# A change to a kernel

A Trainium2 kernel in raw Bass for eight cores. Each change is traced through the code before it is run; then its result is given, and at the end why.

## The inputs

From the reference program:

~~~python
kernel_name = 'mk_adaln_ffn_d2_seqx_r4_e9cbd0'
~~~

The reference program's inputs, by name, type and shape, before any split over the cores:

~~~text
x: float32 [64, 64, 1024]
cond_128: float32 [64, 128]
fside_S_0: float32 [64]
L0_cond_W0: float32 [128, 128]
L0_cond_b0: float32 [128]
L0_cond_W1: float32 [128, 128]
L0_cond_b1: float32 [128]
L0_cond_W2: float32 [128, 8]
L0_cond_b2: float32 [8]
L0_cond_weight: float32 [8, 64, 64, 1]
L0_cond_bias_k: float32 [8, 64]
L0_ffn_A: float32 [64, 16, 1024]
L0_ffn_B: float32 [64, 1024, 16]
L0_ffn_Wr: float32 [64, 1024]
L1_cond_weight: float32 [64, 16, 9]
L1_cond_c_weight: float32 [64, 128]
L1_ffn_qw: int32 [1024, 1024]
L1_ffn_sw: float32 []
L1_ffn_bias: float32 [1024]
~~~

## The kernel

This version passes the check below. Parts that the changes do not touch are left out, as marked.

~~~python
import numpy as np
import concourse.bass as bass
from concourse import mybir
from contextlib import ExitStack
NCORES = 8
def adaln_ffn_core(nc, x, xa, mlp, rowvec, mixk, wr, a1, an, b, q, conv_taps, sw, bias, out):
    f32, f32r, bf16, i32 = mybir.dt.float32, mybir.dt.float32r, mybir.dt.bfloat16, mybir.dt.int32
    ALU, ACT, AX = mybir.AluOpType, mybir.ActivationFunctionType, mybir.AxisListType
    P = 128
    T, _, L = x.shape
    NG, CG = 4, 16
    C = NG * CG
    BT = P // C
    NB = BT * T
    NK = rowvec.shape[1] // T - C // T
    ROWS = T * P
    E = HID = P
    LC = L // P
    KX = wr.shape[1] // LC
    JC = an.shape[0]
    R = JC * P // KX
    D = NO = L
    HALF = 512
    KH = JC // 2
    SCALING = 32.0 / R
    LOWEST = -3.4028234663852886e38
    PH = P // CG
    M = L // PH
    PAD = 4
    NQ = 2
    OG = C // NG
    assert M == P and PH * OG == P and BT == 2 and NB * C == ROWS == HALF and D == 2 * HALF and JC * P == 2 * HALF
    EMB, W0, B0, W1, B1, W2 = 0, NB, NB + HID, NB + HID + 1, NB + 2 * HID + 1, NB + 2 * HID + 2
    B2, FSIDE = 0, T * NK
    WK = 0
    CW = WK + C * NK
    OWN = CW + C
    DIAG = OWN + BT
    BIAS_K = DIAG + NK
    MIXK = BIAS_K + P
    with ExitStack() as ctx:
        base = -(-nc.sbuf_base // 64) * 64
        SIZE = {f32: 4, f32r: 4, i32: 4, bf16: 2}
        free = [base]
        def sb(name, shape, dt=f32, at=free):
            size = SIZE[dt]
            for n in shape[1:]:
                size *= n
            here = at[0]
            at[0] += -(-size // 32) * 32
            return nc.alloc_sbuf_tensor_at(name, shape, dt, offset=here)
        xb_at = [free[0]]
        xb = sb("xb", [P, T, L])
        xb_end = free[0]
        NRAW = 4
# ... lines 56 to 81 left out
        NLATE = 3
# ... lines 83 to 122 left out
        agg_w = sb("agg_w", [P, T, P], f32, xb_at)
        prod = sb("prod", [P, 2, C, NK], f32, xb_at)
        assert xb_at[0] <= xb_end
        bias_hi = sb("bias_hi", [P, T, P], f32r, stage_at)
        ones_r = sb("ones_r", [P, P], f32r, stage_at)
        assert stage_at[0] <= stage_end
        mlp_sb = sb("mlp_sb", [P, NB + 2 * HID + 2 + NK], f32, early_at)
        mixk_sb = sb("mixk_sb", [P, MIXK], f32, early_at)
        rowvec_sb = sb("rowvec_sb", [1, T * NK + C], f32, early_at)
        h_mlp = sb("h_mlp", [HID, 2, NB], f32, early_at)
        h_own = sb("h_own", [HID, T, P], f32, early_at)
        ones = sb("ones", [P, P], f32, early_at)
        l_max = sb("l_max", [P, T], f32, early_at)
        l_sum = sb("l_sum", [P, T], f32, early_at)
        l_inv = sb("l_inv", [P, T], f32, early_at)
        l_exp = sb("l_exp", [P, T, NK], f32, early_at)
        att = sb("att", [P, T, NK], f32, early_at)
        att_diag = sb("att_diag", [P, T, NK], f32, early_at)
        att_own = sb("att_own", [P, T], f32, early_at)
        agg_sum = sb("agg_sum", [P, 2, C], f32, early_at)
        rsw = sb("rsw", [P, KX], f32, early_at)
        warm = sb("warm", [P, 1], f32, early_at)
        assert early_at[0] <= b_hi_end
        s_pre = sb("s_pre", [P, T, KX], f32, early2_at)
        s_all = sb("s_all", [P, T, KX], f32, early2_at)
        best = sb("best", [P, T, 2, 8], f32, early2_at)
        e_sum = sb("e_sum", [P, T], f32, early2_at)
        e_inv = sb("e_inv", [P, T], f32, early2_at)
        gates = sb("gates", [P, T, P // KX, KX], f32, early2_at)
        stack2 = sb("stack2", [P, KX], f32, early2_at)
        ctx_own = sb("ctx_own", [NB, C], f32, early2_at)
        filler = sb("filler", [P, HALF], bf16, early2_at)
        assert early2_at[0] <= b_lo_end
        s_cut = prod[:, 0, :, :].rearrange("p c k -> p (c k)")[:, 0:T * KX].rearrange("p (t k) -> p t k", k=KX)
        s_rest = prod[:, 1, :, :].rearrange("p c k -> p (c k)")[:, 0:T * KX].rearrange("p (t k) -> p t k", k=KX)
        s_exp = prod[:, 0, :, :].rearrange("p c k -> p (c k)")[:, T * KX:2 * T * KX].rearrange("p (t k) -> p t k", k=KX)
        ctx_rows = nc.dram_tensor("ctx_rows", [NB, C], f32, kind="Internal").ap()
        x1_phases = nc.dram_tensor("x1_phases", [T, PH, P, M], f32, kind="Internal").ap()
        ps = ctx.enter_context(nc.psum_tensor("ps", [P, 8, HALF], f32))
        P0 = (0, 1, 2, 3)
        SC_T, SMALL, AGG_B = 4, 5, 7
        MLP, LOGITS, CTX = 0, 2 * NB, 2 * NB + T * NK
        P1 = (6, 7, 0, 1)
        S_PRE, SC, G_T = 0, T * KX, 6
        MIX = ((2, 3, 4, 5), (6, 7, 0, 1), (6, 7, 0, 1), (6, 7, 0, 1))
        X1 = (2, 3)
        Z = (4, 6)
        Y = (0, 1)
        def sem(name):
            return ctx.enter_context(nc.semaphore(name))
        mlp_in, rowvec_in, mixk_in = sem("mlp_in"), sem("rowvec_in"), sem("mixk_in")
        x_in = [sem(f"x_in{t}") for t in range(T)]
        wr_in, taps_in, bias_in = sem("wr_in"), sem("taps_in"), sem("bias_in")
        raw_in = [sem(f"raw_in{i}") for i in range(len(slots))]
        zeroed, consts, stack_sb, filler_sb = sem("zeroed"), sem("consts"), sem("stack_sb"), sem("filler_sb")
        hid_ps, hid_sb, h_own_sb, logits_ps = sem("hid_ps"), sem("hid_sb"), sem("h_own_sb"), sem("logits_ps")
        soft, soft_exp, att_sb, att_own_sb = sem("soft"), sem("soft_exp"), sem("att_sb"), sem("att_own_sb")
        x_hi_sb, x_lo_sb, x_bf_sb = sem("x_hi_sb"), sem("x_lo_sb"), sem("x_bf_sb")
        a0_hi_sb, a1_hi_sb, a0_lo_sb, a1_lo_sb = sem("a0_hi_sb"), sem("a1_hi_sb"), sem("a0_lo_sb"), sem("a1_lo_sb")
        step_ps, p_ps, p_hi_sb, p_lo_sb = sem("step_ps"), sem("p_ps"), sem("p_hi_sb"), sem("p_lo_sb")
        mix_step, agg_w_sb, agg_hi_sb, agg_lo_sb = sem("mix_step"), sem("agg_w_sb"), sem("agg_hi_sb"), sem("agg_lo_sb")
        agg_bf_sb = sem("agg_bf_sb")
        ones_r_sb, bias_hi_sb, bias_lo_sb = sem("ones_r_sb"), sem("bias_hi_sb"), sem("bias_lo_sb")
        bias_terms_sb, agg_b_ps, agg_b_sb = sem("bias_terms_sb"), sem("agg_b_ps"), sem("agg_b_sb")
        ctx_ps, ctx_sb, ctx_out, ctx_in = sem("ctx_ps"), sem("ctx_sb"), sem("ctx_out"), sem("ctx_in")
        wr_hi_sb, wr_lo_sb, rsw_sb, rs_sb = sem("wr_hi_sb"), sem("wr_lo_sb"), sem("rsw_sb"), sem("rs_sb")
        sc_t_ps, sc_t_sb, s_pre_ps, s_pre_sb, sc_ps = (sem("sc_t_ps"), sem("sc_t_sb"), sem("s_pre_ps"), sem("s_pre_sb"),
                                                       sem("sc_ps"))
# ... lines 191 to 203 left out
        LOADS = [(("xa", 0), 4), (("xa", 1), 5), (("xa", 2), 6), (("xa", 3), 7), (("xa", 4), 8), (("xa", 5), 9),
                 (("xa", 6), 10), (("xa", 7), 0), (("a1", 0), 1), (("a1", 1), 2), (("a1", 2), 3), (("a1", 3), 4),
                 (("an", 0), 5), (("an", 1), 6), (("an", 2), 7), (("an", 3), 8),
                 (("an", 4), 0), (("an", 5), 1), (("an", 6), 2), (("an", 7), 3)]
# ... lines 208 to 210 left out
        ORDER = [load for load, _ in LOADS]
        SLOT = dict(LOADS)
        SOURCE = {"xa": xa, "a1": a1, "an": an, "b": b, "q": q}
        def users(which, n):
            place = ORDER.index((which, n))
            return [load for load in ORDER[:place] if SLOT[load] == SLOT[which, n]]
        def raw_of(which, n):
            return slots[SLOT[which, n]]
        def raw_arrived(which, n):
            return raw_in[SLOT[which, n]], 16 * (len(users(which, n)) + 1)
        def a_lo_of(c):
            return a_lo[:, c, :]
        def a1_raw(c):
            return raw_of("a1", c // 2)[:, c % 2 * HALF:(c % 2 + 1) * HALF]
        def pair(t, half):
            at = MIX[t][2 * half]
            return ps[:, at:at + 2, :].rearrange("p k n -> p (k n)").rearrange("p (c u n) -> p c u n", u=2, n=P)
        block = ctx.enter_context(nc.Block())
        @block.sync
        def _(sp):
            def raw_free(which, n):
                if which == "xa":
                    sp.wait_ge(x_lo_sb, n + 1)
                    sp.wait_ge(a0_lo_sb, n + 1)
                elif which == "a1":
                    sp.wait_ge(a1_lo_sb, 2 * n + 2)
                elif which == "an":
                    sp.wait_ge(rs_sb, n + 1)
                elif which == "b":
                    sp.wait_ge(b_lo_sb, n + 1)
                else:
                    sp.wait_ge(q_sb, n + 1)
            def load(which, n):
                if users(which, n):
                    raw_free(*users(which, n)[-1])
                slot = SLOT[which, n]
                dst = slots[slot][:, :]
                sp.dma_start(dst.bitcast(i32) if which == "q" else dst, SOURCE[which][n, :, :]).then_inc(raw_in[slot], 16)
            sp.dma_start(mlp_sb[:, :], mlp).then_inc(mlp_in, 16)
            load("xa", 0)
            sp.dma_start(rowvec_sb[:, :], rowvec).then_inc(rowvec_in, 16)
            load("xa", 1)
            load("xa", 2)
            sp.dma_start(mixk_sb[:, :], mixk).then_inc(mixk_in, 16)
            load("xa", 3)
            load("xa", 4)
            sp.dma_start(wr_raw[:, :, :].rearrange("p c k -> p (c k)"), wr).then_inc(wr_in, 16)
            for c in range(5, LC):
                load("xa", c)
            for n in range(LC // 2):
                load("a1", n)
            for n in range(4):
                load("an", n)
            for n in range(3):
                load("b", n)
            sp.wait_ge(ctx_sb, 1)
            sp.dma_start(ctx_rows, ctx_own[:, :]).then_inc(ctx_out, 16)
            for n in range(4, JC):
                load("an", n)
            sp.wait_ge(ctx_out, 16)
            for n in range(3, 7):
                load("b", n)
            sp.wait_ge(sc_t_ps, 1)
            sp.dma_start(xb[:, 0, :], x[0, :, :]).then_inc(x_in[0], 16)
            sp.wait_ge(rsw_sb, 1)
            sp.wait_ge(agg_b_ps, 1)
            sp.dma_start(xb[:, 1, :], x[1, :, :]).then_inc(x_in[1], 16)
            sp.wait_ge(sc_ps, 1)
            sp.wait_ge(agg_lo_sb, T)
            sp.dma_start(xb[:, 2, :], x[2, :, :]).then_inc(x_in[2], 16)
            load("b", 7)
            sp.wait_ge(gates_sb, 1 + P // KX)
            sp.dma_start(xb[:, 3, :], x[3, :, :]).then_inc(x_in[3], 16)
            sp.dma_start(taps_raw[:, :, :, :].rearrange("p q g n -> p (q g n)"), conv_taps).then_inc(taps_in, 16)
            sp.dma_start(sw_bc[:, :], sw.broadcast_to([P, 1])).then_inc(bias_in, 16)
            sp.dma_start(bias_bc[:, :], bias.broadcast_to([P, NO])).then_inc(bias_in, 16)
            sp.dma_start(ctx_bc[:, :], ctx_rows.rearrange("(one b) o -> one (b o)", one=1)
                         .broadcast_to([P, NB * C])).then_inc(ctx_in, 16)
            for n in range(LC):
                load("q", n)
            def to_runs(t):
                sp.wait_ge(x1_ph_sb, 2 * (t + 1))
                sp.dma_start(x1_phases[t].rearrange("h r m -> r h m"), x1_ph[:, :, :]).then_inc(x1_phases_in[t], 16)
                if t == 0:
                    sp.wait_ge(runs_zeroed, 2)
                else:
                    sp.wait_ge(runs_lo_sb, BT * t)
                sp.wait_ge(x1_phases_in[t], 16)
                for lo, m0 in ((0, 1), (PAD, 0)):
                    sp.dma_start(runs[lo * CG:(lo + PAD) * CG, :, m0:m0 + M],
                                 x1_phases[t, PAD - lo:2 * PAD - lo, :, :].rearrange("h (c a) m -> (h c) a m", c=CG)).then_inc(runs_in[t], 16)
            def store(t):
                for h in range(2):
                    sp.wait_ge(y_sb, 2 * t + h + 1)
                    hs = slice(h * HALF, (h + 1) * HALF)
                    sp.dma_start(out[t, :, hs], xb[:, t, hs]).then_inc(y_out, 16)
# ... lines 307 to 312 left out
        def _(pool):
            pool.memset(ident[:, :], 0.0).then_inc(zeroed, 1)
            pool.wait_ge(zeroed, 1)
            pool.affine_select(out=ident[:, :], in_=ident[:, :], compare_op=ALU.not_equal, fill=1.0,
                               base=0, pattern=[[-1, P]], channel_multiplier=1).then_inc(consts, 1)
            pool.memset(ones[:, :], 1.0).then_inc(consts, 1)
            def hg_round(t, half):
                cs, ts = slice(half * KH, (half + 1) * KH), slice(t * P, (t + 1) * P)
                pool.wait_ge(hg_hi_sb, 2 * t + half + 1)
                pool.tensor_copy(hg_bf[:, cs, ts], hg_hi[:, cs, ts].bitcast(f32)).then_inc(hg_bf_sb, 1)
            def add_bias(t):
                pool.wait_ge(x1_sb, 2 * (t + 1))
                pool.tensor_tensor(xb[:, t, :], xb[:, t, :], bias_bc[:, :], ALU.add).then_inc(x1_bias, 1)
            pool.wait_ge(mixk_in, 16)
            pool.wait_ge(att_own_sb, 2)
            pool.tensor_tensor(bias_terms[:, :, :], mixk_sb[:, BIAS_K:BIAS_K + P].unsqueeze(1).broadcast_to([P, T, P]),
                               att_own[:, :].unsqueeze(2).broadcast_to([P, T, P]), ALU.mult).then_inc(bias_terms_sb, 1)
            pool.wait_ge(bias_in, 32)
            for t in range(T):
                for half in range(2):
                    hg_round(t, half)
                if t >= 1:
                    add_bias(t - 1)
            add_bias(T - 1)
        @block.scalar
        def _(act):
            act.wait_ge(consts, 1)
            act.activation(warm[:, :], ident[:, 0:1], ACT.Gelu)
            act.wait_ge(mlp_in, 16)
            for n, at in enumerate((B0, B1)):
                act.wait_ge(hid_ps, n + 1)
                act.activation(h_mlp[:, n, :], ps[:, SMALL, MLP + n * NB:MLP + (n + 1) * NB], ACT.Gelu,
                               bias=mlp_sb[:, at:at + 1]).then_inc(hid_sb, 1)
            def xa_lead(c):
                act.wait_ge(*raw_arrived("xa", c))
                act.activation(x_hi[:, c, :], raw_of("xa", c)[:, 0:ROWS], ACT.Copy).then_inc(x_hi_sb, 1)
                act.activation(a_hi[:, c, :], raw_of("xa", c)[:, ROWS:ROWS + HALF], ACT.Copy).then_inc(a0_hi_sb, 1)
                act.wait_ge(x_hi_sb, c + 1)
                act.activation(x_bf[:, c, :], x_hi[:, c, :].bitcast(f32), ACT.Copy).then_inc(x_bf_sb, 1)
            def a_lead(c):
                if c < LC - 1:
                    act.wait_ge(step_ps, c + 1)
                else:
                    act.wait_ge(p_ps, T)
                act.wait_ge(*raw_arrived("a1", c // 2))
                act.activation(a_hi[:, c, :], a1_raw(c), ACT.Copy).then_inc(a1_hi_sb, 1)
            def row_sum(n):
                act.wait_ge(*raw_arrived("an", n))
                act.activation(raw_of("an", n)[:, :], raw_of("an", n)[:, :], ACT.Copy,
                               accum_out=rs_t[:, n:n + 1]).then_inc(rs_sb, 1)
            def p_lead(half, t):
                act.wait_ge(p_ps, T * half + t + 1)
                act.activation(p_hi[:, t, half * HALF:(half + 1) * HALF], ps[:, (P0, P1)[half][t], :],
                               ACT.Copy).then_inc(p_hi_sb, 1)
            def agg_lead(t):
                act.wait_ge(agg_w_sb, t + 1)
                act.activation(agg_hl[:, t, 0, :], agg_w[:, t, :], ACT.Copy).then_inc(agg_hi_sb, 1)
                act.wait_ge(agg_hi_sb, t + 1)
                act.activation(agg_bf[:, t, :], agg_hl[:, t, 0, :].bitcast(f32), ACT.Copy).then_inc(agg_bf_sb, 1)
            def b_lead(n):
                act.wait_ge(*raw_arrived("b", n))
                if n == 0:
                    act.wait_ge(a1_lo_sb, LC)
                elif n <= 4:
                    act.wait_ge(rs_sb, n)
                if n >= JC - NLATE:
                    act.wait_ge(sc_ps, 1)
                act.activation(b_hi[:, n, :], raw_of("b", n)[:, :], ACT.Copy).then_inc(b_hi_sb, 1)
            def q_float(n):
                act.wait_ge(*raw_arrived("q", n))
                act.activation(q_hi[:, n, :], raw_of("q", n)[:, :].bitcast(i32), ACT.Copy).then_inc(q_sb, 1)
            def hg_lead(t, half):
                act.wait_ge(hg_sb, 2 * t + half + 1)
                act.activation(hg_hi[:, half * KH:(half + 1) * KH, t * P:(t + 1) * P], stage[:, half, :, :],
                               ACT.Copy).then_inc(hg_hi_sb, 1)
            def runs_lead(t):
                act.wait_ge(runs_in[t], 32)
                if t >= 1:
                    act.wait_ge(conv_ps, BT * t)
                for bt in range(BT):
                    gs = slice(bt * NG, (bt + 1) * NG)
                    act.activation(runs_hi[:, gs, :], runs[:, gs, :], ACT.Copy).then_inc(runs_hi_sb, 1)
            def z_lead(t):
                act.wait_ge(z_sb, BT * (t + 1))
                if t >= 2:
                    act.wait_ge(y_ps, 2 * (t - 1))
                for h in range(2):
                    hs = slice(h * PH // 2, (h + 1) * PH // 2)
                    act.activation(z_hi[t % 2][:, hs, :], z[:, hs, :], ACT.Copy).then_inc(z_hi_sb, 1)
            act.activation(warm[:, :], ident[:, 0:1], ACT.Exp)
            xa_lead(0)
            xa_lead(1)
            xa_lead(2)
            xa_lead(3)
            act.wait_ge(soft, 2)
            act.activation(l_exp[:, :, :], l_exp[:, :, :], ACT.Exp).then_inc(soft_exp, 1)
            xa_lead(4)
            act.wait_ge(wr_in, 16)
            act.activation(wr_parts[:, :, 0:KX], wr_raw[:, :, :], ACT.Copy).then_inc(wr_hi_sb, 1)
            xa_lead(5)
            xa_lead(6)
            act.wait_ge(ctx_ps, 1)
            act.activation(ctx_own[:, :], ps[0:NB, SMALL, CTX:CTX + C], ACT.Copy).then_inc(ctx_sb, 1)
            xa_lead(7)
            act.wait_ge(consts, 2)
            act.activation(ones_r[:, :], ones[:, :], ACT.Copy).then_inc(ones_r_sb, 1)
            act.wait_ge(bias_terms_sb, 1)
            act.activation(bias_hi[:, :, :], bias_terms[:, :, :], ACT.Copy).then_inc(bias_hi_sb, 1)
            a_lead(0)
            a_lead(1)
            a_lead(2)
            agg_lead(0)
            a_lead(3)
            a_lead(4)
            agg_lead(1)
            act.wait_ge(agg_b_ps, 1)
            act.activation(agg_b[:, :, :].rearrange("p t n -> p (t n)"), ps[:, AGG_B, :], ACT.Copy).then_inc(agg_b_sb, 1)
            a_lead(5)
            row_sum(0)
            agg_lead(2)
            row_sum(1)
            a_lead(6)
            row_sum(2)
            agg_lead(3)
            act.wait_ge(sc_t_ps, 1)
            act.activation(sc_t[:, :], ps[:, SC_T, :], ACT.Copy).then_inc(sc_t_sb, 1)
            row_sum(3)
            a_lead(7)
            for t in range(T):
# ... lines 442 to 457 left out
            act.wait_ge(g_t_ps, 1)
            act.activation(g_t[:, :], ps[:, G_T, :], ACT.Copy).then_inc(g_t_sb, 1)
            b_lead(6)
            hg_lead(0, 0)
# ... lines 462 to 467 left out
            act.wait_ge(taps_in, 16)
            act.activation(taps[:, :, :, 0, :], taps_raw[:, :, :, :], ACT.Copy).then_inc(taps_hi_sb, 1)
            act.wait_ge(taps_hi_sb, 1)
            act.activation(taps_bf[:, :, :, :], taps[:, :, :, 0, :].bitcast(f32), ACT.Copy).then_inc(taps_bf_sb, 1)
            act.wait_ge(p_ps, 2 * T)
            act.wait_ge(h_ps, 8)
# ... lines 474 to 484 left out
        def _(dve):
            dve.memset(filler[:, :], 1.0).then_inc(filler_sb, 1)
            dve.wait_ge(consts, 1)
            dve.tensor_tensor(stack2[:, :], ident[:, 0:KX], ident[:, KX:2 * KX], ALU.add).then_inc(stack_sb, 1)
            def xa_rest(c):
                dve.wait_ge(x_hi_sb, c + 1)
                dve.tensor_tensor(x_lo[:, c, :], raw_of("xa", c)[:, 0:ROWS], x_hi[:, c, :].bitcast(f32),
                                  ALU.subtract).then_inc(x_lo_sb, 1)
                dve.wait_ge(a0_hi_sb, c + 1)
                dve.tensor_tensor(a_lo_of(c), raw_of("xa", c)[:, ROWS:ROWS + HALF], a_hi[:, c, :].bitcast(f32),
                                  ALU.subtract).then_inc(a0_lo_sb, 1)
            def a_rest(c):
                dve.wait_ge(a1_hi_sb, c + 1)
                dve.tensor_tensor(a_lo_of(c), a1_raw(c), a_hi[:, c, :].bitcast(f32), ALU.subtract).then_inc(a1_lo_sb, 1)
            def mix_terms(t):
                kernels = mixk_sb[:, WK:WK + C * NK].rearrange("p (o k) -> p o k", k=NK)
                dve.tensor_tensor(prod[:, t % 2, :, :], kernels, att[:, t, :].unsqueeze(1).broadcast_to([P, C, NK]),
                                  ALU.mult).then_inc(mix_step, 1)
            def mix_sum(t):
                dve.wait_ge(mix_step, 2 * t + 1)
                dve.tensor_reduce(agg_sum[:, t % 2, :], prod[:, t % 2, :, :], AX.X, ALU.add).then_inc(mix_step, 1)
                dve.wait_ge(mix_step, 2 * t + 2)
                dve.tensor_tensor(agg_w[:, t, :].rearrange("p (c b g) -> p c b g", b=BT, g=NG),
                                  agg_sum[:, t % 2, :].rearrange("p (c g) -> p c g", g=NG).unsqueeze(2).broadcast_to([P, CG, BT, NG]),
                                  mixk_sb[:, OWN:OWN + BT].unsqueeze(1).unsqueeze(3).broadcast_to([P, CG, BT, NG]),
                                  ALU.mult).then_inc(agg_w_sb, 1)
            def agg_rest(t):
                dve.wait_ge(agg_hi_sb, t + 1)
                dve.tensor_tensor(agg_hl[:, t, 1, :], agg_w[:, t, :], agg_hl[:, t, 0, :].bitcast(f32),
                                  ALU.subtract).then_inc(agg_lo_sb, 1)
            def p_rest(half, t):
                ks = slice(half * HALF, (half + 1) * HALF)
                dve.wait_ge(p_hi_sb, T * half + t + 1)
                dve.tensor_tensor(p_lo[:, t, ks], ps[:, (P0, P1)[half][t], :], p_hi[:, t, ks].bitcast(f32),
                                  ALU.subtract).then_inc(p_lo_sb, 1)
            def gated_sum(t):
# ... lines 521 to 533 left out
            def gated(t):
                ts = slice(t * P, (t + 1) * P)
                for half in range(2):
                    dve.wait_ge(h_sum, 2 * t + half + 1)
                    dve.tensor_tensor(stage[:, half, :, :], stage[:, half, :, :],
                                      g_t[:, ts].unsqueeze(1).broadcast_to([P, KH, P]), ALU.mult).then_inc(hg_sb, 1)
            def hg_rest(t):
                for half in range(2):
                    cs, ts = slice(half * KH, (half + 1) * KH), slice(t * P, (t + 1) * P)
                    dve.wait_ge(hg_hi_sb, 2 * t + half + 1)
                    dve.tensor_tensor(hg_lo[:, cs, ts], stage[:, half, :, :], hg_hi[:, cs, ts].bitcast(f32),
                                      ALU.subtract).then_inc(hg_lo_sb, 1)
            def b_rest(n):
                dve.wait_ge(b_hi_sb, n + 1)
                if n == JC - NLATE:
                    dve.wait_ge(g_t_ps, 1)
                dve.tensor_tensor(b_lo[:, n, :], raw_of("b", n)[:, :], b_hi[:, n, :].bitcast(f32),
                                  ALU.subtract).then_inc(b_lo_sb, 1)
            def x1_half(t, h):
                xs = xb[:, t, h * HALF:(h + 1) * HALF]
                dve.wait_ge(x1_ps, 2 * t + h + 1)
                dve.wait_ge(x_in[t], 16)
                if t >= 1 and h == 0:
                    dve.wait_ge(x1_phases_in[t - 1], 16)
                dve.scalar_tensor_tensor(out=x1_ph[:, :, h * HALF // PH:(h + 1) * HALF // PH].rearrange("p h m -> p m h"),
                                         in0=ps[:, X1[h], :].rearrange("p (m h) -> p m h", h=PH), scalar=SCALING,
                                         in1=xs.rearrange("p (m h) -> p m h", h=PH),
                                         op0=ALU.mult, op1=ALU.add).then_inc(x1_ph_sb, 1)
                dve.scalar_tensor_tensor(out=xs, in0=ps[:, X1[h], :], scalar=SCALING, in1=xs,
                                         op0=ALU.mult, op1=ALU.add).then_inc(x1_sb, 1)
            def runs_rest(t):
                for bt in range(BT):
                    gs = slice(bt * NG, (bt + 1) * NG)
                    dve.wait_ge(runs_hi_sb, BT * t + bt + 1)
                    dve.tensor_tensor(runs_lo[:, gs, :], runs[:, gs, :], runs_hi[:, gs, :].bitcast(f32),
                                      ALU.subtract).then_inc(runs_lo_sb, 1)
            def z_sum(t):
                for bt in range(BT):
                    n = BT * t + bt
                    parts = ps[:, Z[bt]:Z[bt] + 2, :].rearrange("p k n -> p (k n)").rearrange(
                        "p (g q h o) -> p q g h o", g=NG, q=2, h=PH)
                    zs = z[:, :, :].rearrange("p h (o b g) -> p b g h o", b=BT, g=NG)[:, bt, :, :, :]
                    add = ctx_bc[:, n * C:(n + 1) * C].rearrange("p (g o) -> p g o", g=NG).unsqueeze(2).broadcast_to(
                        [P, NG, PH, OG])
                    dve.wait_ge(conv_ps, n + 1)
                    if t >= 1 and bt == 0:
                        dve.wait_ge(z_hi_sb, 2 * t)
                    dve.tensor_tensor(zs, parts[:, 0, :, :, :], add, ALU.add).then_inc(z_step, 1)
                    dve.wait_ge(z_step, n + 1)
                    dve.tensor_tensor(zs, parts[:, 1, :, :, :], zs, ALU.add).then_inc(z_sb, 1)
            def z_rest(t):
                for h in range(2):
                    hs = slice(h * PH // 2, (h + 1) * PH // 2)
                    dve.wait_ge(z_hi_sb, 2 * t + h + 1)
                    dve.tensor_tensor(z_lo[t % 2][:, hs, :], z[:, hs, :], z_hi[t % 2][:, hs, :].bitcast(f32),
                                      ALU.subtract).then_inc(z_lo_sb, 1)
            def result(t):
                dve.wait_ge(x1_bias, t + 1)
                for h in range(2):
                    xs = xb[:, t, h * HALF:(h + 1) * HALF]
                    dve.wait_ge(y_ps, 2 * t + h + 1)
                    dve.scalar_tensor_tensor(out=xs, in0=ps[:, Y[h], :], scalar=sw_bc[:, 0:1], in1=xs,
                                             op0=ALU.mult, op1=ALU.add).then_inc(y_sb, 1)
            dve.wait_ge(hid_sb, 2)
            for t in range(T):
                dve.tensor_copy(h_own[:, t, :].rearrange("p (c b g) -> p c b g", b=BT, g=NG),
                                h_mlp[:, 1, t * BT:(t + 1) * BT].unsqueeze(1).unsqueeze(3).broadcast_to([HID, CG, BT, NG])
                                ).then_inc(h_own_sb, 1)
            xa_rest(0)
            xa_rest(1)
            xa_rest(2)
            logits = ps[:, SMALL, LOGITS:LOGITS + T * NK].rearrange("p (t k) -> p t k", k=NK)
            dve.wait_ge(logits_ps, 1)
            dve.tensor_reduce(l_max[:, :], logits, AX.X, ALU.max).then_inc(soft, 1)
            dve.wait_ge(soft, 1)
            dve.tensor_tensor(l_exp[:, :, :], logits, l_max[:, :].unsqueeze(2).broadcast_to([P, T, NK]),
                              ALU.subtract).then_inc(soft, 1)
            xa_rest(3)
            xa_rest(4)
            dve.wait_ge(soft_exp, 1)
            dve.tensor_reduce(l_sum[:, :], l_exp[:, :, :], AX.X, ALU.add).then_inc(soft, 1)
            dve.wait_ge(soft, 3)
            dve.reciprocal(l_inv[:, :], l_sum[:, :]).then_inc(soft, 1)
            dve.wait_ge(soft, 4)
            dve.tensor_tensor(att[:, :, :], l_exp[:, :, :], l_inv[:, :].unsqueeze(2).broadcast_to([P, T, NK]),
                              ALU.mult).then_inc(att_sb, 1)
            dve.wait_ge(mixk_in, 16)
            dve.wait_ge(att_sb, 1)
            dve.tensor_tensor(att_diag[:, :, :], att[:, :, :],
                              mixk_sb[:, DIAG:DIAG + NK].unsqueeze(1).broadcast_to([P, T, NK]), ALU.mult).then_inc(att_own_sb, 1)
            xa_rest(5)
            dve.wait_ge(att_own_sb, 1)
            dve.tensor_reduce(att_own[:, :], att_diag[:, :, :], AX.X, ALU.add).then_inc(att_own_sb, 1)
            dve.wait_ge(wr_hi_sb, 1)
            dve.tensor_tensor(wr_parts[:, :, KX:2 * KX], wr_raw[:, :, :], wr_parts[:, :, 0:KX].bitcast(f32),
                              ALU.subtract).then_inc(wr_lo_sb, 1)
            xa_rest(6)
            mix_terms(0)
            xa_rest(7)
            mix_sum(0)
            mix_terms(1)
            dve.wait_ge(bias_hi_sb, 1)
            dve.tensor_tensor(bias_lo[:, :, :], bias_terms[:, :, :], bias_hi[:, :, :].bitcast(f32), ALU.subtract).then_inc(bias_lo_sb, 1)
            a_rest(0)
# ... lines 638 to 655 left out
            dve.wait_ge(s_pre_ps, 1)
            dve.tensor_copy(s_pre[:, :, :], ps[:, SMALL, S_PRE:S_PRE + T * KX].rearrange("p (t k) -> p t k", k=KX)).then_inc(s_pre_sb, 1)
            a_rest(7)
            p_rest(0, 2)
            p_rest(0, 3)
            b_rest(0)
            dve.wait_ge(sc_ps, 1)
            dve.tensor_copy(s_all[:, :, :], ps[:, SMALL, SC:SC + T * KX].rearrange("p (t k) -> p t k", k=KX)).then_inc(gate_step, 1)
            dve.wait_ge(gate_step, 1)
            for t in range(T):
# ... lines 666 to 751 left out
        def _(pe):
            def keep_clock(n):
                for _ in range(n):
                    pe.matmul(ps[:, P1[0], :], filler[:, 0:P], filler[:, :], start=True, stop=True)
            def hidden_part(bank, c, t, part, first, final):
                w, v = (x_hi, x_lo, x_bf)[part], a_lo_of(c) if part == 2 else a_hi[:, c, :]
                return pe.matmul(ps[:, bank, :], w[:, c, t * P:(t + 1) * P], v,
                                 start=(first and part == 0), stop=(final and part == 2))
            def step(c):
                for part in range(3):
                    if part == 0:
                        pe.wait_ge(a0_hi_sb, c + 1)
                    elif part == 1:
                        pe.wait_ge(x_lo_sb, c + 1)
                    else:
                        pe.wait_ge(x_bf_sb, c + 1)
                        pe.wait_ge(a0_lo_sb, c + 1)
                    for t in range(T):
                        last = hidden_part(P0[t], c, t, part, c == 0, c == LC - 1)
                        if c == LC - 1 and part == 2:
                            last.then_inc(p_ps, 1)
                if c < LC - 1:
                    last.then_inc(step_ps, 1)
            def rest_of(t, chunks):
                for c in chunks:
                    if t == 0:
                        pe.wait_ge(a1_lo_sb, c + 1)
                    for part in range(3):
                        last = hidden_part(P1[t], c, t, part, c == 0, c == LC - 1)
                if chunks[-1] == LC - 1:
                    last.then_inc(p_ps, 1)
            def scores_t(c):
                for part, v in enumerate((x_hi, x_lo)):
                    last = pe.matmul(ps[:, SC_T, :], wr_parts[:, c, :], v[:, c, :],
                                     start=(c == 0 and part == 0), stop=(c == LC - 1 and part == 1))
                if c == LC - 1:
                    last.then_inc(sc_t_ps, 1)
            def mixed(t):
                for n in range(JC):
                    at = n % 2 * 2 * P
                    bank = MIX[t][n // 2]
                    ks = slice(n * P, (n + 1) * P)
                    pe.matmul(ps[:, bank, at:at + 2 * P], p_hi[:, t, ks], agg_hl[:, t, :, :].rearrange("p u n -> p (u n)"),
                              start=True, stop=False)
                    last = pe.matmul(ps[:, bank, at:at + P], p_lo[:, t, ks], agg_bf[:, t, :], start=False, stop=True)
                    if n % 2 == 1:
                        last.then_inc(h_ps, 1)
            def project(t):
                ts = slice(t * P, (t + 1) * P)
                def lead(h, c):
                    hs = slice(h * HALF, (h + 1) * HALF)
                    pe.matmul(ps[:, X1[h], :], hg_hi[:, c, ts], b_hi[:, c, hs], start=(c == 0), stop=False)
                    pe.matmul(ps[:, X1[h], :], hg_lo[:, c, ts], b_hi[:, c, hs], start=False, stop=False)
                def rest(h, c):
                    hs = slice(h * HALF, (h + 1) * HALF)
                    return pe.matmul(ps[:, X1[h], :], hg_bf[:, c, ts], b_lo[:, c, hs], start=False, stop=(c == JC - 1))
                for h in range(2):
                    if t >= 1:
# ... lines 810 to 830 left out
            def convolve(t):
                for bt in range(BT):
# ... lines 833 to 835 left out
                    def lead(g, s):
                        at = g % 2 * 2 * P
                        return pe.matmul(ps[:, Z[bt] + g // 2, at:at + 2 * P], runs_hi[:, bt * NG + g, s:s + M],
                                         taps[:, s, g, :, :].rearrange("p u n -> p (u n)"), start=(s == 0), stop=(s == NQ - 1))
                    def rest(g, s):
                        at = g % 2 * 2 * P
                        pe.matmul(ps[:, Z[bt] + g // 2, at:at + P], runs_lo[:, bt * NG + g, s:s + M], taps_bf[:, s, g, :],
                                  start=False, stop=False)
                    for pair_of in ((0, 2), (1, 3)):
                        for g in pair_of:
                            lead(g, 0)
                        for g in pair_of:
                            for s in range(NQ):
                                rest(g, s)
                        for g in pair_of:
                            last = lead(g, 1)
                    last.then_inc(conv_ps, 1)
            def quantized(t):
                for h in range(2):
                    hs = slice(h * HALF, (h + 1) * HALF)
                    if t >= 1:
                        pe.wait_ge(y_sb, 2 * (t - 1) + h + 1)
                    for c in range(LC):
                        if h == 0 and c % (LC // 2) == 0:
                            pe.wait_ge(z_lo_sb, 2 * t + c // (LC // 2) + 1)
                        for part, w in enumerate((z_hi[t % 2], z_lo[t % 2])):
                            last = pe.matmul(ps[:, Y[h], :], w[:, c, :], q_hi[:, c, hs],
                                             start=(c == 0 and part == 0), stop=(c == LC - 1 and part == 1))
                    last.then_inc(y_ps, 1)
            pe.wait_ge(filler_sb, 1)
            keep_clock(5)
            pe.wait_ge(mlp_in, 16)
            pe.matmul(ps[:, SMALL, MLP:MLP + NB], mlp_sb[:, W0:W0 + HID], mlp_sb[:, EMB:EMB + NB], start=True, stop=True).then_inc(hid_ps, 1)
            pe.wait_ge(hid_sb, 1)
            pe.matmul(ps[:, SMALL, MLP + NB:MLP + 2 * NB], mlp_sb[:, W1:W1 + HID], h_mlp[:, 0, :], start=True, stop=True).then_inc(hid_ps, 1)
            keep_clock(6)
            step(0)
            step(1)
            pe.wait_ge(consts, 2)
            pe.wait_ge(rowvec_in, 16)
            pe.wait_ge(hid_sb, 2)
            pe.matmul(ps[:, SMALL, LOGITS:LOGITS + T * NK], ones[0:1, :], rowvec_sb[:, B2:B2 + T * NK], start=True, stop=False)
            for t in range(T):
                at = LOGITS + t * NK
                pe.wait_ge(h_own_sb, t + 1)
                last = pe.matmul(ps[:, SMALL, at:at + NK], h_own[:, t, :], mlp_sb[:, W2:W2 + NK], start=False, stop=(t == T - 1))
            last.then_inc(logits_ps, 1)
            step(2)
            step(3)
            pe.wait_ge(mixk_in, 16)
            pe.matmul(ps[0:NB, SMALL, CTX:CTX + C], mlp_sb[:, EMB:EMB + NB], mixk_sb[:, CW:CW + C], start=True, stop=False)
            pe.matmul(ps[0:NB, SMALL, CTX:CTX + C], ones[0:1, 0:NB], rowvec_sb[:, FSIDE:FSIDE + C], start=False, stop=True).then_inc(ctx_ps, 1)
            step(4)
            step(5)
            pe.wait_ge(ones_r_sb, 1)
            pe.wait_ge(bias_hi_sb, 1)
            pe.matmul(ps[:, AGG_B, :], ones_r[:, :], bias_hi[:, :, :].rearrange("p t n -> p (t n)"), start=True, stop=False)
            pe.wait_ge(bias_lo_sb, 1)
            pe.matmul(ps[:, AGG_B, :], ones_r[:, :], bias_lo[:, :, :].rearrange("p t n -> p (t n)"),
                      start=False, stop=True).then_inc(agg_b_ps, 1)
            pe.wait_ge(wr_lo_sb, 1)
            for c in range(4):
                scores_t(c)
            step(6)
            for c in range(4, LC):
                pe.wait_ge(x_lo_sb, c + 1)
                scores_t(c)
            step(7)
            pe.wait_ge(stack_sb, 1)
            pe.wait_ge(sc_t_sb, 1)
            pe.wait_ge(hid_sb, 2)
            pe.wait_ge(soft, 2)
            pe.wait_ge(ctx_sb, 1)
            for t in range(T):
                last = pe.matmul(ps[:, SMALL, S_PRE + t * KX:S_PRE + (t + 1) * KX], sc_t[:, t * P:(t + 1) * P], stack2[:, :], start=True, stop=True)
            last.then_inc(s_pre_ps, 1)
            rest_of(0, range(0, LC // 2))
            pe.wait_ge(agg_b_sb, 1)
# ... lines 914 to 916 left out
            for t in range(T):
                at = SC + t * KX
                pe.matmul(ps[:, SMALL, at:at + KX], agg_w[:, t, :], s_pre[:, t, :], start=True, stop=False)
                last = pe.matmul(ps[:, SMALL, at:at + KX], agg_b[:, t, :], rsw[:, :], start=False, stop=True)
            last.then_inc(sc_ps, 1)
            rest_of(0, range(LC // 2, LC))
# ... lines 923 to 957 left out
def kernel(x, cond_128, fside_S_0, L0_cond_W0, L0_cond_b0, L0_cond_W1, L0_cond_b1, L0_cond_W2, L0_cond_b2,
# ... lines 959 to 962 left out
    P = 128
    x = np.asarray(x)
    batches, C, L = x.shape
    NB = batches // NCORES
    T = NB * C // P
    LC = L // P
    cond = np.asarray(cond_128)
    A, B, Wr, q = np.asarray(L0_ffn_A), np.asarray(L0_ffn_B), np.asarray(L0_ffn_Wr), np.asarray(L1_ffn_qw)
    KX, R, D = A.shape
    JC = KX * R // P
    NK = L0_cond_bias_k.shape[0]
    HALF = JC * P // 2
    an = A.transpose(1, 0, 2).reshape(JC * P, L)
    at = an.reshape(2, HALF, LC, P).transpose(0, 2, 3, 1)
    a1 = at[1].reshape(LC // 2, 2, P, HALF).transpose(0, 2, 1, 3).reshape(LC // 2, P, 2 * HALF)
    b = B.transpose(2, 0, 1).reshape(JC, P, D)
    wr = Wr.reshape(KX, LC, P).transpose(2, 1, 0).reshape(P, LC * KX)
    PH = L // P
    qt = q.reshape(q.shape[0], P, PH).transpose(2, 1, 0)
    w = np.asarray(L1_cond_weight)
    CO, CG, TAPS = w.shape
    NG, BT = C // CG, P // C
    wk = np.asarray(L0_cond_weight).reshape(NK, NG, CG, NG, CG).transpose(4, 3, 2, 1, 0)
    wk = np.broadcast_to(wk[:, None], (CG, BT, NG, CG, NG, NK)).reshape(P, C * NK)
    own = np.zeros((CG, BT, NG, BT), np.float32)
    diag = np.zeros((CG, BT, NG, NK), np.float32)
    bias_rows = np.zeros((CG, BT, NG, CG, BT, NG), np.float32)
    for bt in range(BT):
        own[:, bt, :, bt] = 1
        for k in range(NK):
            diag[k, bt, 0, k] = 1
            bias_rows[k, bt, 0, :, bt, :] = np.asarray(L0_cond_bias_k)[k].reshape(NG, CG).T
    mixk = np.concatenate([wk, np.asarray(L1_cond_c_weight).T, own.reshape(P, BT), diag.reshape(P, NK),
                           bias_rows.reshape(P, P)], 1)
    rowvec = np.concatenate([np.tile(np.asarray(L0_cond_b2), T), np.asarray(fside_S_0)])[None, :]
# ... lines 998 to 1002 left out
    shared = {"rowvec": rowvec, "mixk": mixk, "wr": wr, "a1": a1, "an": an.reshape(JC, P, L), "b": b, "q": qt,
              "conv_taps": bands, "sw": np.asarray(L1_ffn_sw).reshape(1, 1), "bias": np.asarray(L1_ffn_bias)[None, :]}
    shared = {name: np.ascontiguousarray(v) for name, v in shared.items()}
    inputs = []
    for core in range(NCORES):
        mine = slice(core * NB, (core + 1) * NB)
        mlp = np.concatenate([cond[mine].T, np.asarray(L0_cond_W0), np.asarray(L0_cond_b0)[:, None],
                              np.asarray(L0_cond_W1), np.asarray(L0_cond_b1)[:, None], np.asarray(L0_cond_W2)], 1)
        rows = x[mine].reshape(T, BT, NG, CG, L).transpose(0, 3, 1, 2, 4).reshape(T * P, L)
        xa = np.concatenate([rows.T.reshape(LC, P, T * P), at[0]], 2)
        inputs.append({"x": np.ascontiguousarray(rows.reshape(T, P, L)), "xa": np.ascontiguousarray(xa),
                       "mlp": np.ascontiguousarray(mlp), **shared})
    nc = bacc.Bacc("TRN2", target_bir_lowering=False)
    aps = {name: nc.dram_tensor(name, v.shape, mybir.dt.from_np(v.dtype), kind="ExternalInput").ap()
           for name, v in inputs[0].items()}
    out = nc.dram_tensor("out", (T, P, L), mybir.dt.float32, kind="ExternalOutput").ap()
    adaln_ffn_core(nc, out=out, **aps)
    res = run_bass_kernel_spmd(nc, inputs, core_ids=list(range(NCORES)))
    return np.concatenate([r["out"].reshape(T, CG, BT, NG, L).transpose(0, 2, 3, 1, 4).reshape(NB, C, L) for r in res.results], 0)
~~~

## The check

Each version is built for the chip and then run in the instruction-level simulator with its race detector on. The run must end, and the outputs must be finite and agree with the reference within bounds. A version can fail by a data race, a semaphore race, a deadlock, NaN or inf, wrong values, a read of memory that it has not written, or a refusal by the build. The simulator fills memory that was never written with NaN and refuses most reads of bytes that still belong to an earlier tile. The race detector takes semaphore waits and drains, with what follows from them, as order. Queue order serves between TensorE's matmuls and transposes, except in the row-tile case below; on another engine it does not order a compute instruction's write after an earlier compute instruction's read, whatever the distance. It also counts as data races, when nothing orders them, two engines on one PSUM bank and 32-partition quadrant, reads included; two matmuls from different row tiles of one tiling mode into one bank and quadrant; and two Pool instructions in which different Q7 cores both read or both write the same 16 partitions, the cores being counted from each operand's start partition. A wait on an engine's compute instruction covers its earlier compute instructions. Most reads of SBUF or PSUM bytes last written under another tensor's name are refused, padding included.

## Change 1, to the kernel above

~~~diff
--- before.py
+++ after.py
@@ -161,7 +161,7 @@
         ps = ctx.enter_context(nc.psum_tensor("ps", [P, 8, HALF], f32))
         P0 = (0, 1, 2, 3)
         SC_T, SMALL, AGG_B = 4, 5, 7
-        MLP, LOGITS, CTX = 0, 2 * NB, 2 * NB + T * NK
+        MLP, LOGITS = 0, 2 * NB
         P1 = (6, 7, 0, 1)
         S_PRE, SC, G_T = 0, T * KX, 6
         MIX = ((2, 3, 4, 5), (6, 7, 0, 1), (6, 7, 0, 1), (6, 7, 0, 1))
@@ -246,10 +246,10 @@
                 slot = SLOT[which, n]
                 dst = slots[slot][:, :]
                 sp.dma_start(dst.bitcast(i32) if which == "q" else dst, SOURCE[which][n, :, :]).then_inc(raw_in[slot], 16)
+            load("xa", 0)
             sp.dma_start(mlp_sb[:, :], mlp).then_inc(mlp_in, 16)
-            load("xa", 0)
+            load("xa", 1)
             sp.dma_start(rowvec_sb[:, :], rowvec).then_inc(rowvec_in, 16)
-            load("xa", 1)
             load("xa", 2)
             sp.dma_start(mixk_sb[:, :], mixk).then_inc(mixk_in, 16)
             load("xa", 3)
@@ -338,11 +338,11 @@
         def _(act):
             act.wait_ge(consts, 1)
             act.activation(warm[:, :], ident[:, 0:1], ACT.Gelu)
-            act.wait_ge(mlp_in, 16)
-            for n, at in enumerate((B0, B1)):
+            def hidden(n):
+                act.wait_ge(mlp_in, 16)
                 act.wait_ge(hid_ps, n + 1)
                 act.activation(h_mlp[:, n, :], ps[:, SMALL, MLP + n * NB:MLP + (n + 1) * NB], ACT.Gelu,
-                               bias=mlp_sb[:, at:at + 1]).then_inc(hid_sb, 1)
+                               bias=mlp_sb[:, (B0, B1)[n]:(B0, B1)[n] + 1]).then_inc(hid_sb, 1)
             def xa_lead(c):
                 act.wait_ge(*raw_arrived("xa", c))
                 act.activation(x_hi[:, c, :], raw_of("xa", c)[:, 0:ROWS], ACT.Copy).then_inc(x_hi_sb, 1)
@@ -399,10 +399,12 @@
                 for h in range(2):
                     hs = slice(h * PH // 2, (h + 1) * PH // 2)
                     act.activation(z_hi[t % 2][:, hs, :], z[:, hs, :], ACT.Copy).then_inc(z_hi_sb, 1)
+            xa_lead(0)
+            hidden(0)
+            xa_lead(1)
+            hidden(1)
+            xa_lead(2)
             act.activation(warm[:, :], ident[:, 0:1], ACT.Exp)
-            xa_lead(0)
-            xa_lead(1)
-            xa_lead(2)
             xa_lead(3)
             act.wait_ge(soft, 2)
             act.activation(l_exp[:, :, :], l_exp[:, :, :], ACT.Exp).then_inc(soft_exp, 1)
@@ -412,7 +414,7 @@
             xa_lead(5)
             xa_lead(6)
             act.wait_ge(ctx_ps, 1)
-            act.activation(ctx_own[:, :], ps[0:NB, SMALL, CTX:CTX + C], ACT.Copy).then_inc(ctx_sb, 1)
+            act.activation(ctx_own[:, :], ps[0:NB, P1[0], 0:C], ACT.Copy).then_inc(ctx_sb, 1)
             xa_lead(7)
             act.wait_ge(consts, 2)
             act.activation(ones_r[:, :], ones[:, :], ACT.Copy).then_inc(ones_r_sb, 1)
@@ -594,21 +596,21 @@
                     dve.wait_ge(y_ps, 2 * t + h + 1)
                     dve.scalar_tensor_tensor(out=xs, in0=ps[:, Y[h], :], scalar=sw_bc[:, 0:1], in1=xs,
                                              op0=ALU.mult, op1=ALU.add).then_inc(y_sb, 1)
+            xa_rest(0)
+            xa_rest(1)
             dve.wait_ge(hid_sb, 2)
             for t in range(T):
                 dve.tensor_copy(h_own[:, t, :].rearrange("p (c b g) -> p c b g", b=BT, g=NG),
                                 h_mlp[:, 1, t * BT:(t + 1) * BT].unsqueeze(1).unsqueeze(3).broadcast_to([HID, CG, BT, NG])
                                 ).then_inc(h_own_sb, 1)
-            xa_rest(0)
-            xa_rest(1)
             xa_rest(2)
+            xa_rest(3)
             logits = ps[:, SMALL, LOGITS:LOGITS + T * NK].rearrange("p (t k) -> p t k", k=NK)
             dve.wait_ge(logits_ps, 1)
             dve.tensor_reduce(l_max[:, :], logits, AX.X, ALU.max).then_inc(soft, 1)
             dve.wait_ge(soft, 1)
             dve.tensor_tensor(l_exp[:, :, :], logits, l_max[:, :].unsqueeze(2).broadcast_to([P, T, NK]),
                               ALU.subtract).then_inc(soft, 1)
-            xa_rest(3)
             xa_rest(4)
             dve.wait_ge(soft_exp, 1)
             dve.tensor_reduce(l_sum[:, :], l_exp[:, :, :], AX.X, ALU.add).then_inc(soft, 1)
@@ -863,14 +865,14 @@
                                              start=(c == 0 and part == 0), stop=(c == LC - 1 and part == 1))
                     last.then_inc(y_ps, 1)
             pe.wait_ge(filler_sb, 1)
-            keep_clock(5)
+            keep_clock(9)
+            step(0)
             pe.wait_ge(mlp_in, 16)
             pe.matmul(ps[:, SMALL, MLP:MLP + NB], mlp_sb[:, W0:W0 + HID], mlp_sb[:, EMB:EMB + NB], start=True, stop=True).then_inc(hid_ps, 1)
+            step(1)
             pe.wait_ge(hid_sb, 1)
             pe.matmul(ps[:, SMALL, MLP + NB:MLP + 2 * NB], mlp_sb[:, W1:W1 + HID], h_mlp[:, 0, :], start=True, stop=True).then_inc(hid_ps, 1)
-            keep_clock(6)
-            step(0)
-            step(1)
+            step(2)
             pe.wait_ge(consts, 2)
             pe.wait_ge(rowvec_in, 16)
             pe.wait_ge(hid_sb, 2)
@@ -880,11 +882,10 @@
                 pe.wait_ge(h_own_sb, t + 1)
                 last = pe.matmul(ps[:, SMALL, at:at + NK], h_own[:, t, :], mlp_sb[:, W2:W2 + NK], start=False, stop=(t == T - 1))
             last.then_inc(logits_ps, 1)
-            step(2)
             step(3)
             pe.wait_ge(mixk_in, 16)
-            pe.matmul(ps[0:NB, SMALL, CTX:CTX + C], mlp_sb[:, EMB:EMB + NB], mixk_sb[:, CW:CW + C], start=True, stop=False)
-            pe.matmul(ps[0:NB, SMALL, CTX:CTX + C], ones[0:1, 0:NB], rowvec_sb[:, FSIDE:FSIDE + C], start=False, stop=True).then_inc(ctx_ps, 1)
+            pe.matmul(ps[0:NB, P1[0], 0:C], mlp_sb[:, EMB:EMB + NB], mixk_sb[:, CW:CW + C], start=True, stop=False)
+            pe.matmul(ps[0:NB, P1[0], 0:C], ones[0:1, 0:NB], rowvec_sb[:, FSIDE:FSIDE + C], start=False, stop=True).then_inc(ctx_ps, 1)
             step(4)
             step(5)
             pe.wait_ge(ones_r_sb, 1)
~~~

### Trace

1. Hunks, in order.
 - Constants: `CTX` is dropped from `MLP, LOGITS = 0, 2 * NB`; bank 5 (`SMALL`) loses the context columns.
 - SP: `load("xa", 0)` now precedes the `mlp` DMA, and `load("xa", 1)` precedes `rowvec`. Slots 4 and 5, `mlp_in`, `rowvec_in`.
 - ACT: the loop over B0/B1 becomes `hidden(n)`; bank 5, `hid_ps`, `hid_sb`, `mlp_in`.
 - ACT order: xa_lead(0), hidden(0), xa_lead(1), hidden(1), xa_lead(2), warm Exp, xa_lead(3).
 - ACT: `ctx_own` is read from `ps[0:NB, P1[0], 0:C]`, bank 6.
 - DVE: xa_rest(0) and (1) go before the `hid_sb` wait; xa_rest(3) goes before the logits reads.
 - PE: keep_clock(9), step(0), hidden 0, step(1), hidden 1, step(2), logits, step(3). keep_clock(6) is gone.
 - PE: the two context matmuls write bank 6, partitions 0:NB, columns 0:64.

2. Sizes. C = 64, BT = 2, NB*C = 512, so NB = 8 and T = 4. D = 1024, so L = 1024 and LC = 8. P0 is banks 0 to 3, P1[0] is bank 6. Context columns 0:64 fit the 512 of the bank.

3. SP order. `load` waits only if `users(which, n)` is non-empty. xa 0 to 7 use slots 4,5,6,7,8,9,10,0, all distinct and first uses, so none waits. Each slot semaphore goes to 16, and `raw_arrived("xa", c)` asks for 16. `mlp_in` still gets its 16 once, and so does `rowvec_in`. The first slot reuse, a1 3 into slot 4, waits for `x_lo_sb >= 1` and `a0_lo_sb >= 1`. Those come from xa_rest(0), which itself waited for `a0_hi_sb >= 1`, so both ACT reads of the slot are covered.

4. Can the new order form a cycle? Walk it by hand.
 - ACT: `consts >= 1`, warm Gelu, xa_lead(0) gives x_hi_sb=1, a0_hi_sb=1, x_bf_sb=1. DVE after filler and stack2: xa_rest(0) gives x_lo_sb=1, a0_lo_sb=1. Neither needs PE.
 - PE: keep_clock(9) after `filler_sb`; step(0) needs those five counts at 1; step_ps=1. Then `mlp_in`, hid_ps=1.
 - ACT hidden(0): hid_ps>=1 is met, hid_sb=1; xa_lead(1) brings its counts to 2. DVE xa_rest(1) brings its counts to 2, before its `hid_sb` wait.
 - PE step(1) needs 2 of each: met. Then hid_sb>=1, hid_ps=2.
 - ACT hidden(1): hid_sb=2; xa_lead(2): counts 3.
 - DVE: `hid_sb >= 2`, four h_own copies, h_own_sb=4, xa_rest(2): counts 3. PE step(2) is met.
 - PE logits: `consts >= 2` from Pool, `rowvec_in`, hid_sb=2, h_own_sb up to 4; logits_ps=1.
 No cycle up to there.

5. Middle stretch. ACT xa_lead(3) needs only the slot arrival, and then ACT waits for `soft >= 2`. DVE xa_rest(3) needs x_hi_sb>=4, which comes before that ACT wait. DVE then waits for logits_ps, which PE gives before step(3). soft reaches 2; ACT Exp gives soft_exp=1; xa_lead(4). DVE xa_rest(4) needs x_hi_sb>=5, and ACT reaches it since soft is 2 already. PE step(3), context with mixk_in, step(4), step(5) then find counts 4, 5, 6. For step(5), xa_rest(5) follows att_diag, which needs soft_exp and mixk_in only. From there the sequence is that of the printed remainder; the last trip, step(7), needs xa_lead(7), behind ctx_ps=1 only, and xa_rest(7), behind mix_terms(0).

6. Bank 5 sharing, PE against ACT. PE writes hidden 0 and ACT reads after hid_ps 1; PE's next write of the bank waits for hid_sb 1. ACT's second read ends at hid_sb 2, and PE waits for `hid_sb` 2 ahead of the logits matmuls. The steps placed between touch only banks 0 to 3. Each pair is ordered both ways.

7. Bank 5, PE against DVE. DVE reads logits twice, soft 1 and soft 2. Moving xa_rest(3) ahead means step(3) no longer implies these reads are finished. Does a PE write to bank 5 follow without that order? The context matmuls come next, but they now name `P1[0]`, bank 6. The next bank 5 write is S_PRE, behind `pe.wait_ge(soft, 2)`. The hazard that the reordering opens is avoided by moving the bank.

8. Bank 6. Before the context come only keep_clock writes, from PE itself. Queue order serves between TensorE's matmuls and transposes, except in the row-tile case. The Trainium skill's PSUM page says a `first_mm` matmul clears the written bits of its bank and quadrants and overwrites; the first context matmul has start=True, and the second, start=False, adds on the same 8 partitions and 64 columns. The K=1 matmul takes its operands from partition 0, as do the K=128 ones, so no second row tile position arises.

9. After ctx_ps ACT reads bank 6 into ctx_own. Does PE write bank 6 meanwhile? step(4) to step(7) write banks 0 to 3, the bias matmuls bank 7, scores_t bank 4. `rest_of(0, ...)` writes P1[0] = 6 at c = 0, and `pe.wait_ge(ctx_sb, 1)` stands ahead of the S_PRE matmuls before it. Ordered. No DVE instruction among the printed ones touches bank 6 by then.

10. Dropping keep_clock(6) removes no increment or wait. The 9 filler matmuls only write bank 6 and read filler, after `filler_sb`.

11. `warm` is written twice by ACT. hidden(1) waits for hid_ps 2, which PE gives after hid_sb 1, an ACT increment later than the Gelu warm. The second write is therefore ordered by semaphores. The bias operand `mlp_sb[:, (B0, B1)[n]...]` is a [128,1] column behind `mlp_in`; same columns as before.

12. Accumulation in banks 0 to 3: start is on c == 0, part 0, stop at c == 7. The hidden and logits matmuls between steps have start=True in bank 5, so no bits of banks 0 to 3 are cleared. h_own is computed from h_mlp after hid_sb 2, and rowvec, ones and mixk are waited for before use. The results are the same sums.

13. Early buffers. h_mlp, h_own, l_exp and ctx_own keep their addresses and their readers. The over-writers of the early buffers in the b_hi region, from b_lead(5) on, stand behind `sc_ps >= 1` and, on ACT, behind b_lead(0) and its `a1_lo_sb >= LC`. That count comes from a_rest(7) on DVE, after a1_hi_sb 8, whose ACT instruction waited for `p_ps >= T`, thus after the early PE reads. The slot and overlay layout lies partly in left-out lines and is not altered.

14. Weighing. No step found a failure. The riskiest access is the context result in bank 6, shared with rest_of; `pe.wait_ge(ctx_sb, 1)` closes it. Next is the early xa_rest(3), closed by the bank move and `pe.wait_ge(soft, 2)`. The forecast is that the version runs to the end and agrees with the reference.

Verdict before the run: it passes the check (chance of passing: 93 in 100).

### Result

The version passed the check.

## Why change 1 passed

A near version failed with a data race:

~~~text
PsumBankConflict: PSUM bank conflict (core 0): DVE READ(ps) and the earlier PE WRITE(ps) both use PSUM bank 5, partitions 0-31, and nothing orders them: the earlier instruction is PE instruction #65 and engine DVE is only synchronized with PE instructions through #52.
Prior Instruction I-1024 :  PE Matmult wait:S[mixk_in]>=16 out=[dt.float32@ps_set+2608:[[4096, 8], [1, 64]]] in=[dt.float32@mixk_sb_108_set+512:[[714, 128], [1, 64]], dt.float32@mlp_sb_107_set:[[274, 128], [1, 8]]] start_tensor_calc=True stop_tensor_calc=False tile_size=(128, 32) tile_position=(0, 0) 
[cut]
~~~

From that version to this one:

~~~diff
--- before.py
+++ after.py
@@ -162,5 +162,5 @@
         P0 = (0, 1, 2, 3)
         SC_T, SMALL, AGG_B = 4, 5, 7
-        MLP, LOGITS, CTX = 0, 2 * NB, 2 * NB + T * NK
+        MLP, LOGITS = 0, 2 * NB
         P1 = (6, 7, 0, 1)
         S_PRE, SC, G_T = 0, T * KX, 6
@@ -415,5 +415,5 @@
             xa_lead(6)
             act.wait_ge(ctx_ps, 1)
-            act.activation(ctx_own[:, :], ps[0:NB, SMALL, CTX:CTX + C], ACT.Copy).then_inc(ctx_sb, 1)
+            act.activation(ctx_own[:, :], ps[0:NB, P1[0], 0:C], ACT.Copy).then_inc(ctx_sb, 1)
             xa_lead(7)
             act.wait_ge(consts, 2)
@@ -885,6 +885,6 @@
             step(3)
             pe.wait_ge(mixk_in, 16)
-            pe.matmul(ps[0:NB, SMALL, CTX:CTX + C], mlp_sb[:, EMB:EMB + NB], mixk_sb[:, CW:CW + C], start=True, stop=False)
-            pe.matmul(ps[0:NB, SMALL, CTX:CTX + C], ones[0:1, 0:NB], rowvec_sb[:, FSIDE:FSIDE + C], start=False, stop=True).then_inc(ctx_ps, 1)
+            pe.matmul(ps[0:NB, P1[0], 0:C], mlp_sb[:, EMB:EMB + NB], mixk_sb[:, CW:CW + C], start=True, stop=False)
+            pe.matmul(ps[0:NB, P1[0], 0:C], ones[0:1, 0:NB], rowvec_sb[:, FSIDE:FSIDE + C], start=False, stop=True).then_inc(ctx_ps, 1)
             step(4)
             step(5)
~~~

The delicate place is PSUM bank 5. DVE reads the logits there twice, and the passing kernel's context matmuls write the same bank after `step(3)`. There DVE's `xa_rest(3)` stood behind both reads, so `step(3)`'s `pe.wait_ge(x_lo_sb, c + 1)`, with count 4, also covered them.

Change 1 puts `xa_rest(3)` ahead of the reads, so count 4 no longer says anything about them. The near version kept the context in `SMALL`, and its message names a DVE read and PE's write at `ps_set+2608` with nothing ordering them. 2608 is 5 * 512 + 48, the old `CTX` column of bank 5. The DVE instruction is cut off, but the counts place it. The printed PE code issues 9 + 12 + 1 + 12 + 1 + 12 + 5 = 52 matmuls up to the one that increments `logits_ps`, and `step(3)` adds 12, so #65 is the first context matmul. A DVE read of bank 5 that is synchronized with PE only through #52 stands behind `logits_ps` and ahead of any later wait on PE, so it is one of the two logits reads.

The passing version writes `ps[0:NB, P1[0], 0:C]`, bank 6. The next PE write to bank 5 is S_PRE, behind `pe.wait_ge(soft, 2)`. In bank 6, ACT's read is ordered before `rest_of` by `pe.wait_ge(ctx_sb, 1)`.

The deciding rule, from the message and the Trainium skill's PSUM page, is that two engines on one bank and 32-partition quadrant must be ordered, even at disjoint columns. Neither version's chip behaviour was run.

The trace in hindsight. The forecast was right; step 7 decided it, and step 9 closed bank 6.
- Step 4, "needs those five counts": `step` waits on four; `x_hi_sb` is only implied.
- Step 5, "needs soft_exp and mixk_in only": `att_sb` is waited for too. "behind ctx_ps=1 only": `wr_in` and `soft` waits also precede `xa_lead(7)`.
- Step 12, "hidden and logits matmuls between steps have start=True": the four `h_own` matmuls have `start=False`. They write bank 5, so banks 0 to 3 stay untouched.

Step 13 rests partly on the left-out overlay layout. The pass settles that layout and the wait order for the simulator.

To carry over. When an instruction whose count another engine waits for is moved ahead of PSUM reads on its own engine, check which later writes to that bank relied on that count to cover the reads.
